# A change to a kernel

A Trainium2 kernel in raw Bass. Each change is traced through the code before it is run; then its result is given, and at the end why.

## The kernel

This version passes the check below. Parts that the changes do not touch are left out, as marked.

~~~python
from contextlib import ExitStack
import concourse.bass as bass
from concourse import mybir
F32 = mybir.dt.float32
BF16 = mybir.dt.bfloat16
I32 = mybir.dt.int32
ALU = mybir.AluOpType
ACT = mybir.ActivationFunctionType
AX = mybir.AxisListType
DVE = mybir.EngineType.DVE
SP = mybir.EngineType.SP
P = 128
J = 4
CHUNK = P * J
W0 = 64
W = 40
PARTS = 3
WP = W * PARTS
WIN_ROWS = WP + 3
REGS = 16
LN_EPS = 1e-5
BANK = 512
def gnn_pair(nc, n_nodes, n_edges, io):
    n_chunks = -(-n_edges // CHUNK)
    last_start = n_edges - CHUNK
    repeated = (n_chunks * CHUNK - n_edges) // J
# ... lines 27 to 30 left out
    columns = padded + W0
    dst_rows = padded + -(-WIN_ROWS // PARTS)
    n_pairs = -(-n_chunks // 2)
    GB = 4
    n_groups = -(-n_blocks // GB)
    blocks_of = [min(GB, n_blocks - GB * g) for g in range(n_groups)]
# ... lines 37 to 43 stand in the diff
        def sb(name, shape, dt=F32):
            return ctx.enter_context(nc.sbuf_tensor(name, shape, dt))
# ... lines 46 to 51 stand in the diff
        gate_h = sums[:, 1, :]
        x_rows = sb("x_rows", [P, n_blocks, P])
        x_rows_flat = x_rows[:, :, :].rearrange("p b f -> p (b f)")
        x1_rows = sb("x1_rows", [P, n_blocks, P])
        h_cols = sb("h_cols", [P, padded])
        ring = sb("ring", [P, 21 * BANK])
        edge_ring = ring[:, 0:V_SLOTS * SUPER * J * P].rearrange("p (s c j f) -> p s c j f", s=V_SLOTS, c=SUPER, j=J)
# ... lines 59 to 66 left out
        chunk_dst = early_temp(row_groups * CHUNK).bitcast(I32).rearrange("p (g e) -> p g e", g=row_groups)
        starts = early_temp(row_groups * P)
# ... lines 69 to 75 left out
        lane_dst = sb("lane_dst", [P, n_chunks, J])
        extent = sb("extent", [P, row_groups, 2])
        widest = sb("widest", [1, 2])
        widest_i = sb("widest_i", [1, 1], I32)
        ident = sb("ident", [P, P])
        ident_b = sb("ident_b", [P, P], BF16)
        ones = sb("ones", [P, P])
        ones_b = sb("ones_b", [P, P], BF16)
# ... lines 84 to 89 stand in the diff
        w_edge = sb("w_edge", [P, P])
        w_glob = sb("w_glob", [64, P])
        glob_col = sb("glob_col", [64, 1])
        glob = sb("glob", [64, PARTS])
        w1 = sb("w1", [P, P])
        we1_src = sb("we1_src", [P, P])
# ... lines 96 to 101 left out
        bias_rest = early_temp(3 * P)[0:PARTS, :].rearrange("p (v f) -> p v f", v=3)
        bias_b = early_temp(PARTS * 3 * P // 2)[0:PARTS, :].bitcast(BF16).rearrange("p (k v f) -> p k v f", k=PARTS, v=3)
        bias_parts = sb("bias_parts", [PARTS, 3, P], BF16)
        inv_count = sb("inv_count", [P, n_blocks])
        wide = {n: sb(n + "_all", [P, P]) for n in ("g1", "bt1", "we2", "g2", "bt2")}
        behind = ring[:, V_SLOTS * SUPER * J * P:]
# ... lines 108 to 115 stand in the diff
        pad_rows = sb("pad_rows", [(dst_rows - padded) * PARTS, P], BF16)
        shift = sb("shift", [P, 1])
        far_dst = sb("far_dst", [P, J])
        far_src = sb("far_src", [P, J], I32)
        far_token = sb("far_token", [P, J], I32)
# ... lines 121 to 128 left out
        def temp(cols, dt=F32, depth=2):
            a = ring[:, at[0]:at[0] + cols * depth]
# ... lines 131 to 133 left out
        GC = GB * P
        pre = temp(GC)
        soft = temp(GC)
        y1 = temp(GC)
        x1_cols = temp(GC)
        z1 = temp(GC)
        rest = temp(GC)
# ... lines 141 to 144 left out
        END_SLOTS = SRC_SLOTS
        mix_rows = x_rows
        src_out = temp(2 * GC, depth=SRC_SLOTS)
        last_z = src_out[:, :, 0:GC]
        last_y = src_out[:, :, GC:2 * GC]
        dst_at = at[0]
# ... lines 151 to 160 stand in the diff
        bank = [ctx.enter_context(nc.psum_tensor(f"bank{i}", [P, BANK], F32)) for i in range(8)]
        const_bank = bank[7]
# ... lines 163 to 168 stand in the diff
                names[name] = sem("s_" + name)
            return names[name]
        def need(eng, name, n):
            if n >= 0:
                eng.wait_ge(done(name), n + 1)
        def loaded(eng, name, n=1):
            eng.wait_ge(done(name), 16 * n)
        def slot_uses(k, slots):
            return (n_groups - k + slots - 1) // slots
        def whole_blocks(g):
            return blocks_of[g] - (1 if g == n_groups - 1 and tail_nodes else 0)
        def out_dmas(k, end):
            return sum((whole_blocks(g) > 0) + (whole_blocks(g) < blocks_of[g]) for g in range(k, end, 2))
        def block_cols(g):
            return slice(g * GC, g * GC + blocks_of[g] * P)
        def chunk_start(c):
            return min(c * CHUNK, last_start)
        edge_rows = io["edge_attr_128"]
        def edges_of(c, n):
            s = chunk_start(c)
            return edge_rows[s:s + n * CHUNK, :].rearrange("(c p j) f -> p c (j f)", c=n, j=J)
# ... lines 190 to 194 left out
        slot_total = [0] * V_SLOTS
        super_ready = []
        for s in range(n_supers):
            slot_total[s % V_SLOTS] += 16 * len(super_loads(s))
            super_ready.append(slot_total[s % V_SLOTS])
        edge_in = [sem(f"s_edge_in{i}") for i in range(V_SLOTS)]
        gather_in = [sem(f"s_gather_in{i}") for i in range(G_SLOTS)]
        window_in = [sem(f"s_window_in{i}") for i in range(Q_SLOTS // Q_BATCH)]
        def window_batch(c):
            k = c // Q_BATCH
# ... lines 205 to 210 stand in the diff
                for out, v, hot in zip(outs, values, hots):
                    last = eng.matmul(out, hot[:, j, :], v[:, j, :], start=(j == 0), stop=(j == J - 1), skip_group_check=True)
            return last
        def edge_counts(eng, out, hots):
            half = hots.bitcast(BF16).rearrange("p c j (w t) -> p c j w t", t=2)
            for j in range(J):
                last = eng.matmul(out, ones_b[:, :], half[:, :, j, :, 1], start=(j == 0), stop=(j == J - 1), skip_group_check=True)
            return last
        def make_onehot(eng, out, dst, rows):
            return eng.tensor_tensor(out, iota1[:, :].unsqueeze(1).to_broadcast([P, rows, W0]),
                                     dst.unsqueeze(2).to_broadcast([P, rows, W0]), ALU.is_equal)
        def make_onehot3(eng, out, dst):
            return eng.tensor_tensor(out, iota3_p.unsqueeze(1).to_broadcast([P, J, WP]),
                                     dst.unsqueeze(2).to_broadcast([P, J, WP]), ALU.is_equal)
        def turn_onehot3(eng, out, hot):
            for j in range(J):
                last = eng.transpose(out[:, j, :], hot[:, j, :], ident_b[:, :])
            return last
        def dst_part(eng, out, hot_t, win):
            for j in range(J):
                last = eng.matmul(out[:, j, :], hot_t[:, j, :], win, start=True, stop=True, skip_group_check=True)
            return last
        def add_src_part(eng, out, rows_):
            return eng.tensor_tensor(out, out, rows_[:, :, 0:P], ALU.add)
        def edge_dots(eng, out, hid):
            for j in range(J):
                last = eng.scalar_tensor_tensor(hid[:, j, :], hid[:, j, :], 0.0, wide["we2"][:, :], ALU.max,
                                                ALU.mult, accum_out=out[:, j:j + 1])
            return last
        def weigh(eng, out, dst, wt):
            for j in range(J):
                last = eng.tensor_scalar(out[:, j, :], iota1_p, dst[:, j:j + 1], wt[:, j:j + 1], ALU.is_equal, ALU.mult)
            return last
        def weighted_sums(eng, out, rows_, hot):
            for j in range(J):
                last = eng.matmul(out, rows_[:, j, P:2 * P], hot[:, j, :], start=(j == 0), stop=(j == J - 1))
            return last
# ... lines 248 to 256 left out
        def further_windows(eng, layer, body):
            width = (W0, W)[layer]
            need(eng, "widest", 0)
            reach_all = eng.value_load(widest_i[0:1, 0:1], min_val=0, max_val=n_nodes - 1)
            with eng.If(reach_all > width - 1):
                count = eng.alloc_register(f"item{layer}")
                eng.reg_mov(count, 0)
                with eng.Fori(0, n_chunks) as c:
                    first = eng.value_load(start_row[0:1, bass.ds(c, 1)], min_val=0, max_val=n_nodes - 1)
                    end = eng.value_load(end_row[0:1, bass.ds(c, 1)], min_val=0, max_val=n_nodes)
                    with eng.If(first + width < end):
                        with eng.Fori(first + width, end, width) as start:
                            eng.reg_add(count, count, 1)
                            body(eng.snap(count, min_val=1, max_val=1 << 20), c, start,
# ... lines 271 to 282 stand in the diff
            return min(2, n_chunks - 2 * q) * W0
        def hot_slots(q):
            first = 2 * (q % HOT_PAIRS)
            return slice(first, first + min(2, n_chunks - 2 * q))
        def pair_bank(q):
            return bank[(2, 3, 6)[q % 3]]
        def pair_out(q):
            return pair_bank(q)[:, 0:4 * W0].rearrange("p (t k w) -> p t k w", t=2, k=2)
        block = ctx.enter_context(nc.Block())
        @block.sync
        def _(eng):
            for g in range(row_groups):
                n = min(P, n_chunks - g * P)
# ... lines 296 to 301 stand in the diff
                    k = c - s * SUPER
                    eng.dma_start(edge_ring[:, s % V_SLOTS, k:k + n, :, :].rearrange("p c j f -> p c (j f)"),
                                  edges_of(c, n)).then_inc(edge_in[s % V_SLOTS], 16)
            def far_edges(item, c, start, first):
                row = eng.value_load(edge_row[0:1, bass.ds(c, 1)], min_val=0, max_val=last_start // J)
# ... lines 307 to 312 left out
            def src_table_out(g):
# ... lines 314 to 316 left out
                eng.dma_start(src_table[g * GC:g * GC + nb * P, :].rearrange("(b p) f -> p b f", p=P),
                              src_out[:, g % SRC_SLOTS, 0:nb * 2 * P].rearrange("p (b f) -> p b f", b=nb)).then_inc(done(f"src_table{g % SRC_SLOTS}"), 16)
            def dst_table_out(g):
                nb = blocks_of[g]
                need(eng, "part2", g)
                eng.dma_start(dst_table[g * GC * PARTS:(g * GC + nb * P) * PARTS, :].rearrange("(b p s) f -> p b (s f)", p=P, s=PARTS),
                              dst_out[:, g % 2, 0:nb * PARTS * P].rearrange("p (b f) -> p b f", b=nb)).then_inc(done(f"dst_table{g % 2}"), 16)
            run_stages(n_groups, [(0, src_table_out), (DST_AT - NORM2_AT - 2, dst_table_out)])
# ... lines 325 to 335 stand in the diff
            def far_window(item, c, start, first):
                row = eng.snap(start * PARTS, min_val=0, max_val=PARTS * n_nodes)
                eng.wait_ge(done("far_acc2"), item)
                eng.dma_start(window[:, 0, :], dst_table[bass.ds(row, WIN_ROWS), :]).then_inc(done("far_window"), 16)
            need(eng, "hidden", n_chunks - 1)
            further_windows(eng, 1, far_window)
            for g in range(n_groups):
# ... lines 343 to 346 left out
                if full:
                    eng.dma_start(io["out"][g * GC:g * GC + full * P, :].rearrange("(b p) f -> p b f", p=P),
# ... lines 349 to 351 left out
            for k in range(2):
                loaded(eng, f"out{k}", out_dmas(k, n_groups))
        @block.gpsimd
        def _(eng):
            eng.memset(ident[:, :], 0.0).then_inc(done("blank"), 1)
            eng.memset(ident_b[:, :], 0.0).then_inc(done("blank"), 1)
            eng.memset(ones[:, :], 1.0)
# ... lines 359 to 362 left out
            eng.iota(iota_i[:, :], pattern=[[1, W], [0, PARTS]], base=0, channel_multiplier=0)
            eng.iota(iota1_i[:, :], pattern=[[1, W0]], base=0, channel_multiplier=0)
            eng.iota(edge_row[:, :], pattern=[[P, n_chunks]], base=0, channel_multiplier=0).then_inc(done("blank"), 1)
            need(eng, "blank", 2)
            for m in (ident, ident_b):
                last = eng.affine_select(out=m[:, :], in_=m[:, :], compare_op=ALU.not_equal, fill=1.0, base=0,
                                         pattern=[[-1, P]], channel_multiplier=1)
            last.then_inc(done("constants"), 1)
# ... lines 371 to 390 left out
            loaded(eng, "small", N_SMALL)
            loaded(eng, "x_rows", 2 if tail_nodes else 1)
            run_stages(n_groups, [(2, residual), (NORM2_AT, gain)])
            loaded(eng, "lane_src")
            for k in range(min(SRC_SLOTS, n_groups)):
                loaded(eng, f"src_table{k}", slot_uses(k, SRC_SLOTS))
            need(eng, "res", n_groups - 1)
            for c in range(n_chunks):
                need(eng, "wsum", c - G_SLOTS)
                if c == own_slots:
                    need(eng, "part2", n_groups - 1)
                for j in range(J):
                    t = c * J + j
                    eng.indirect_dma_start(gathered(c)[:, j, :], None, src_table,
                                           bass.IndirectOffsetOnAxis(ap=lane_src[:, t:t + 1], axis=0)).then_inc(gather_in[c % G_SLOTS], 16)
# ... lines 406 to 411 left out
            need(eng, "wsum", n_chunks - 1)
            further_windows(eng, 1, far_gather)
            need(eng, "acc2_all", 0)
            def apart(g):
                cols = block_cols(g)
                need(eng, "mix_mul", g - 2)
                eng.tensor_tensor(soft[:, g % 2, 0:blocks_of[g] * P], aggr[:, cols], h_cols[:, cols], ALU.subtract).then_inc(done("apart"), 1)
# ... lines 419 to 424 left out
            run_stages(n_groups, [(1, mix_mul), (0, apart)])
            for g in range(n_groups):
# ... lines 427 to 436 left out
        def _(eng):
            def load(dst, src):
                eng.dma_start(dst, src).then_inc(done("small"), 16)
            small = [
# ... lines 441 to 447 left out
                (be2_all[:, :], io["L1_gnn_be2"].rearrange("(a k) -> a k", a=1).partition_broadcast(P)),
                (bias[:, 0, :], io["L1_gnn_b1"].rearrange("(a k) -> a k", a=1).partition_broadcast(PARTS)),
                (bias[:, 1, :], io["L1_gnn_be1"].rearrange("(a k) -> a k", a=1).partition_broadcast(PARTS)),
                (wide["g1"][:, :], io["L1_gnn_g1"].rearrange("(a k) -> a k", a=1).partition_broadcast(P)),
                (wide["bt1"][:, :], io["L1_gnn_bt1"].rearrange("(a k) -> a k", a=1).partition_broadcast(P)),
                (wide["we2"][:, :], io["L1_gnn_We2"].rearrange("k a -> a k").partition_broadcast(P)),
                (wide["g2"][:, :], io["L1_gnn_g2"].rearrange("(a k) -> a k", a=1).partition_broadcast(P)),
                (wide["bt2"][:, :], io["L1_gnn_bt2"].rearrange("(a k) -> a k", a=1).partition_broadcast(P)),
            ]
            assert len(small) == N_SMALL
            for dst, src in small:
                load(dst, src)
# ... lines 460 to 465 stand in the diff
                eng.dma_start(lane_src[:, :], io["src_by_lane"]).then_inc(done("lane_src"), 16)
            eng.preload_act_table_set("natural_log_exp_and_others")
# ... lines 468 to 473 stand in the diff
                if q == max(n_pairs - LATE_PAIRS, 0):
                    late_loads()
                need(eng, "pair_mm", q)
                need(eng, "pair_turn", q - 2)
                r = pair_nodes(q)
                eng.activation(pair_rows[0:r, q % 2, :], bank[q % 2][0:r, 0:P], ACT.Copy).then_inc(done("pair_rows"), 1)
                if q and q % GROUP_EVERY == 0 and q // GROUP_EVERY <= n_groups:
                    xw_out(q // GROUP_EVERY - 1)
            for g in range(min((n_pairs - 1) // GROUP_EVERY, n_groups), n_groups):
                xw_out(g)
            def far_rows(item, c, start, first):
                eng.wait_ge(done("far_mm"), item)
                eng.activation(pair_rows[0:W0, 0, :], pair_sums_of(0), ACT.Copy).then_inc(done("far_rows"), 1)
# ... lines 487 to 508 left out
            def norm1_act(g):
                need(eng, "offset1", g)
                last = None
                for b in range(DVE_BLOCKS, blocks_of[g]):
                    last = eng.activation(x1_rows[:, g * GB + b, :], y1[:, g % 2, b * P:(b + 1) * P], ACT.Identity,
                                          bias=offset[:, g % 2, b:b + 1], scale=rstd[:, g % 2, b:b + 1])
                if last is None:
                    eng.sem_inc(done("norm1_act"), 1)
                else:
                    last.then_inc(done("norm1_act"), 1)
            def x1_turned(g):
# ... lines 520 to 522 left out
                eng.activation(x1_cols[:, g % 2, 0:n], bank[1][:, 0:n], ACT.Copy).then_inc(done("x1_cols"), 1)
            def relu(g):
                nb = blocks_of[g]
                need(eng, "offset", g)
                if g >= SRC_SLOTS:
                    loaded(eng, f"src_table{g % SRC_SLOTS}", g // SRC_SLOTS)
                o = src_out[:, g % SRC_SLOTS, 0:nb * 2 * P].rearrange("p (b f) -> p b f", b=nb)[:, :, P:2 * P]
                eng.activation(o, z1[:, g % 2, 0:nb * P].rearrange("p (b f) -> p b f", b=nb), ACT.Relu).then_inc(done("relu"), 1)
            def h_turned(g):
                n = blocks_of[g] * P
                need(eng, "h_turn", g)
                if g == 0:
                    need(eng, "xw_mm", n_groups - 1)
                eng.activation(h_cols[:, block_cols(g)], bank[3][:, 0:n], ACT.Copy).then_inc(done("h_cols"), 1)
            def src_rows(g):
                nb = blocks_of[g]
                need(eng, "src_mm", g)
                if g >= SRC_SLOTS:
                    loaded(eng, f"src_table{g % SRC_SLOTS}", g // SRC_SLOTS)
                o = src_out[:, g % SRC_SLOTS, 0:nb * 2 * P].rearrange("p (b f) -> p b f", b=nb)[:, :, 0:P]
                eng.activation(o, bank[4][:, 0:nb * P].rearrange("p (b f) -> p b f", b=nb), ACT.Copy).then_inc(done("src_rows"), 1)
            def part(g, k):
                return dst_out[:, g % 2, 0:blocks_of[g] * PARTS * P].rearrange("p (b s f) -> p b s f", s=PARTS, f=P)[:, :, k, :]
            def part0(g):
                nb = blocks_of[g]
                need(eng, "dst_mm", g)
                if g >= 2:
                    loaded(eng, f"dst_table{g % 2}", g // 2)
                eng.activation(part(g, 0), bank[5][:, 0:nb * P].rearrange("p (b f) -> p b f", b=nb), ACT.Copy).then_inc(done("part0"), 1)
            def part1(g):
                nb = blocks_of[g]
                need(eng, "rest", g)
                eng.activation(part(g, 1), rest[:, g % 2, 0:nb * P].rearrange("p (b f) -> p b f", b=nb), ACT.Copy).then_inc(done("part1"), 1)
            run_stages(n_groups, [
                (4, norm1_act), (NORM2_AT + 2, h_turned), (4, x1_turned), (1, softplus),
# ... lines 558 to 567 stand in the diff
                eng.activation(weight[:, c % 4, :], logit[:, c % 4, :], ACT.Sigmoid, bias=be2_all[:, 0:1]).then_inc(done("weight"), 1)
                if c % GROUP_EVERY == GROUP_EVERY // 2 and 0 < c // GROUP_EVERY <= n_groups:
                    gate_h_out(c // GROUP_EVERY - 1)
            def gate_h_out(g):
                need(eng, "gate_h_mm", g)
# ... lines 573 to 584 stand in the diff
            def gate(g):
                n = blocks_of[g] * P
                need(eng, "gate_logit", g)
                eng.activation(pre[:, g % 2, 0:n], pre[:, g % 2, 0:n], ACT.Sigmoid).then_inc(done("gate"), 1)
            def mix_out(g):
                nb = blocks_of[g]
                need(eng, "mix_turn", g)
                eng.activation(mix_rows[:, g * GB:g * GB + nb, :].rearrange("p b f -> p (b f)"), bank[2 + g % 2][:, 0:nb * P],
                               ACT.Copy).then_inc(done("mix_rows"), 1)
            run_stages(n_groups, [(0, gate), (3, mix_out)])
            eng.preload_act_table_set("natural_log_exp_and_others")
            need(eng, "moments3", n_groups - 1)
# ... lines 597 to 600 left out
            def out_norm(g):
                need(eng, "mix_rows", g)
                need(eng, "res2", g - END_SLOTS)
                for b in range(blocks_of[g]):
                    k = g * GB + b
                    last = eng.activation(last_z[:, g % END_SLOTS, b * P:(b + 1) * P], mix_rows[:, k, :], ACT.Identity,
                                          bias=offset_all[:, k:k + 1], scale=rstd_all[:, k:k + 1])
                last.then_inc(done("out_norm"), 1)
            run_stages(n_groups, [
                (2, lambda g: inverse_std(g, "moments4", rstd2, moments2, "rstd4", "out_rows")), (0, out_norm)])
        @block.tensor
        def _(eng):
            need(eng, "constants", 0)
            for g in range(row_groups):
                n = min(P, n_chunks - g * P)
                for k in range(2):
# ... lines 617 to 622 stand in the diff
                       skip_group_check=True).then_inc(done("glob_mm"), 1)
            def xw(g):
                nb = blocks_of[g]
                if g == 0:
                    loaded(eng, "x_cols")
                    need(eng, "bias_parts", 0)
                need(eng, "xw", g - 2)
                for b in range(nb):
                    o = bank[4 + g % 2][:, b * P:(b + 1) * P]
                    n0 = (g * GB + b) * P
                    eng.matmul(o, h_cols[:, n0:n0 + P], w_node[:, :], start=True, stop=False)
                    last = eng.matmul(o, ones_b[0:PARTS, :], bias_parts[:, 2, :], start=False, stop=True)
                last.then_inc(done("xw_mm"), 1)
            def pair_mm(q):
                chunks = range(2 * q, min(2 * q + 2, n_chunks))
                s = 2 * q // SUPER
                if 2 * q % SUPER == 0:
                    eng.wait_ge(edge_in[s % V_SLOTS], super_ready[s])
# ... lines 641 to 643 left out
                edge_sums(eng, [pair_sums_of(c) for c in chunks],
                          [edge_ring[:, s % V_SLOTS, c % SUPER, :, :] for c in chunks],
# ... lines 646 to 648 left out
            def pair_turn(q):
# ... lines 650 to 652 left out
                if q % GROUP_EVERY == GROUP_EVERY - 1 and q // GROUP_EVERY < n_groups:
                    xw(q // GROUP_EVERY)
            run_stages(n_pairs, [(0, pair_mm), (1, pair_turn)])
            for g in range(min(n_pairs // GROUP_EVERY, n_groups), n_groups):
# ... lines 657 to 667 left out
            def per_block(g, out, lhs, rhs, added=None, turn=False):
                for b in range(blocks_of[g]):
                    o = out[:, b * P:(b + 1) * P]
                    if turn:
                        last = eng.transpose(o, lhs(b), ident[:, :])
                    else:
                        last = eng.matmul(o, lhs(b), rhs, start=True, stop=added is None)
                        if added is not None:
                            last = eng.matmul(o, ones_b[0:PARTS, :], bias_parts[:, added, :], start=False, stop=True)
                return last
            def mean_mm(g):
                need(eng, "pre", g - 1)
                for b in range(g * GB, g * GB + blocks_of[g]):
                    last = eng.matmul(count_out[:, b:b + 1], sums[0:1, 1, b * P:(b + 1) * P], ones[0:1, 0:1],
                                      start=True, stop=True, skip_group_check=True)
                last.then_inc(done("count_mm"), 1)
                per_block(g, bank[0], lambda b: sums[:, 0, (g * GB + b) * P:(g * GB + b + 1) * P], w_edge[:, :]).then_inc(done("mean_mm"), 1)
            def x1_turn(g):
# ... lines 686 to 688 left out
                per_block(g, bank[1], lambda b: x1_rows[:, g * GB + b, :], None, turn=True).then_inc(done("x1_turn"), 1)
# ... lines 690 to 693 left out
            def h_turn(g):
                need(eng, "relu", g)
                need(eng, "h_cols", g - 1)
                per_block(g, bank[3], lambda b: src_out[:, g % SRC_SLOTS, b * 2 * P + P:(b + 1) * 2 * P], None, turn=True).then_inc(done("h_turn"), 1)
            def h_block(g, b):
                return h_cols[:, (g * GB + b) * P:(g * GB + b + 1) * P]
            def src_mm(g):
                need(eng, "h_cols", g)
                need(eng, "src_rows", g - 1)
                per_block(g, bank[4], lambda b: h_block(g, b), we1_src[:, :]).then_inc(done("src_mm"), 1)
            def dst_mm(g):
                need(eng, "rest", g - 1)
                per_block(g, bank[5], lambda b: h_block(g, b), we1_dst[:, :], added=1).then_inc(done("dst_mm"), 1)
            run_stages(n_groups, [
# ... lines 708 to 738 stand in the diff
                eng.wait_ge(done("far_weigh"), item)
                weighted_sums(eng, window_out(0), gathered(0), weighted[:, 0, :, :]).then_inc(done("far_wsum"), 1)
            further_windows(eng, 1, far)
            need(eng, "acc2_all", 0)
            def gate_mm(g):
                n = blocks_of[g] * P
                need(eng, "gate_logit", g - 2)
                eng.matmul(bank[g % 2][:, 0:n], wg_a[:, :], aggr[:, block_cols(g)], start=True, stop=True).then_inc(done("gate_mm"), 1)
            def mix_turn(g):
                need(eng, "mix", g)
                need(eng, "mix_rows", g - 2)
                per_block(g, bank[2 + g % 2], lambda b: aggr[:, (g * GB + b) * P:(g * GB + b + 1) * P], None, turn=True).then_inc(done("mix_turn"), 1)
            run_stages(n_groups, [(0, gate_mm), (3, mix_turn)])
        @block.vector
        def _(eng):
            own = done("dve")
            made = [0]
            def step(ins):
                made[0] += 1
                ins.then_inc(own, 1)
# ... lines 759 to 764 stand in the diff
            for g in range(row_groups):
                n = min(P, n_chunks - g * P)
                for k, op in enumerate((ALU.min, ALU.max)):
                    last = eng.tensor_reduce(extent[0:n, g, k:k + 1], chunk_dst[0:n, g, :], AX.X, op)
            last.then_inc(done("extent"), 1)
            need(eng, "extent", 0)
            need(eng, "constants", 0)
            for g in range(row_groups):
                n = min(P, n_chunks - g * P)
                for k in range(2):
                    if g:
                        eng.wait_ge(done("extent_mm"), 2 * (g - 1) + k + 1)
                    eng.tensor_scalar(diag[0:n, k, 0:n], ident[0:n, 0:n], extent[0:n, g, k:k + 1], None, ALU.mult).then_inc(done("diag"), 1)
            eng.wait_ge(done("extent_mm"), 2 * row_groups)
            low, high = bank[4][:, 0:n_chunks], bank[5][:, 0:n_chunks]
# ... lines 780 to 783 left out
            step(eng.tensor_tensor(reach[0:1, 0:n_chunks], high[0:1, :], starts[0:1, 0:n_chunks], ALU.subtract))
# ... lines 785 to 787 left out
            loaded(eng, "lane_dst_i")
            step(eng.tensor_copy(lane_dst[:, :, :], lane_dst_i[:, :, :]))
            step(eng.tensor_tensor(lane_dst[:, :, :], lane_dst[:, :, :],
                                   starts[:, 0:n_chunks].unsqueeze(2).to_broadcast([P, n_chunks, J]), ALU.subtract))
            if repeated:
                step(eng.memset(lane_dst[0:repeated, n_chunks - 1, :], -1.0))
            loaded(eng, "small", N_SMALL)
            eng.tensor_copy(glob[:, :], glob_col[:, 0:1].to_broadcast([64, PARTS])).then_inc(done("glob"), 1)
            need(eng, "glob_mm", 0)
            step(eng.tensor_copy(bias[:, 2, :], bank[4][0:PARTS, 0:P]))
            step(eng.tensor_copy(bias_b[:, 0, :, :], bias[:, :, :]))
            step(eng.tensor_tensor(bias_rest[:, :, :], bias[:, :, :], bias_b[:, 0, :, :], ALU.subtract))
            step(eng.tensor_copy(bias_b[:, 1, :, :], bias_rest[:, :, :]))
            step(eng.tensor_tensor(bias_b[:, 2, :, :], bias_rest[:, :, :], bias_b[:, 1, :, :], ALU.subtract))
            step(eng.tensor_scalar(bias_parts[:, :, :], bias_b[:, 0, :, :], ident[0:PARTS, 0:1], None, ALU.mult))
            for k in range(1, PARTS):
                step(eng.scalar_tensor_tensor(bias_parts[:, :, :], bias_b[:, k, :, :], ident[0:PARTS, k:k + 1],
                                              bias_parts[:, :, :], ALU.mult, ALU.add))
# ... lines 806 to 812 stand in the diff
                            lane_dst[:, 2 * q:end, :].rearrange("p c j -> p (c j)"), (end - 2 * q) * J).then_inc(done("hot"), 1)
            def acc(q):
                nonlocal regs
                need(eng, "pair_turn", q)
                for c in range(2 * q, min(2 * q + 2, n_chunks)):
# ... lines 818 to 820 left out
                    add_window(eng, sums[:, :, :], regs[c % REGS], W0, pair_out(q)[:, :, c % 2, :]).then_inc(done("acc"), 1)
            run_stages(n_pairs, [(0, hot), (3, acc)])
            def far_item(item, c, start, first, width, dst_out_):
# ... lines 824 to 828 left out
                eng.tensor_scalar(dst_out_, lane_dst[:, bass.ds(c, 1), :].rearrange("p a j -> p (a j)"), shift[:, 0:1], None, ALU.subtract)
                eng.drain()
            def far_sums(item, c, start, first):
                far_item(item, c, start, first, W0, far_dst[:, :])
                make_onehot(eng, onehot[:, 0, :, :], far_dst[:, :], J).then_inc(done("far_hot"), 1)
                eng.wait_ge(done("far_turn0"), item)
                add_window(eng, sums[:, :, :], start, W0, pair_out(0)[:, :, 0, :]).then_inc(done("far_acc"), 1)
# ... lines 836 to 840 left out
            def pre_(g):
# ... lines 842 to 848 left out
                for b in range(blocks_of[g]):
                    k = g * GB + b
                    last = eng.scalar_tensor_tensor(pre[:, g % 2, b * P:(b + 1) * P], bank[0][:, b * P:(b + 1) * P],
                                                    inv_count[:, k:k + 1], x1_rows[:, k, :], ALU.mult, ALU.add)
                last.then_inc(done("pre"), 1)
# ... lines 854 to 865 left out
            def bn_moments(g, y, st, out, name):
                nb = blocks_of[g]
                for b in range(nb):
                    last = eng.bn_stats(st[:, g % 2, b, :], y[:, b * P:(b + 1) * P])
                last.then_inc(done(name + "_stats"), 1)
                need(eng, name + "_stats", g)
                for b in range(nb):
                    last = eng.bn_aggr(out[:, b, :], st[:, g % 2, b, :])
                last.then_inc(done(name), 1)
# ... lines 875 to 877 left out
            def normalize(g, out, y, rs, mom, blocks=GB):
                for b in range(min(blocks, blocks_of[g])):
                    last = eng.tensor_scalar(out(b), y[:, b * P:(b + 1) * P], mom[:, g % 2, b, 0:1], rs[:, g % 2, b:b + 1], ALU.subtract, ALU.mult)
                return last
# ... lines 882 to 895 left out
            def rest_(g):
# ... lines 897 to 901 left out
                eng.tensor_tensor(r, bank[5][:, 0:nb * P].rearrange("p (b f) -> p b f", b=nb), three[:, :, 0, :], ALU.subtract).then_inc(done("rest"), 1)
            def part2(g):
# ... lines 904 to 907 left out
                eng.tensor_tensor(three[:, :, 2, :], r, three[:, :, 1, :], ALU.subtract).then_inc(done("part2"), 1)
            run_stages(n_groups, [
                (4, norm1), (1, pre_), (2, soft_sum), (3, moments1_), (NORM2_AT, norm2), (5, moments2_),
                (DST_AT + 1, rest_), (DST_AT + 2, part2)])
            need(eng, "mean_mm", n_groups - 1)
            step(eng.memset(aggr, 0.0))
            def x1_offset(g):
                nb = blocks_of[g]
# ... lines 916 to 926 stand in the diff
                add_src_part(eng, hidden(c), gathered(c)).then_inc(done("hidden_sum"), 1)
            def logits(c):
                need(eng, "hidden_sum", c)
                need(eng, "weight", c - 4)
                edge_dots(eng, logit[:, c % 4, :], hidden(c)).then_inc(done("logit"), 1)
            def weigh_(c):
                need(eng, "weight", c)
                need(eng, "wsum", c - 3)
                weigh(eng, weighted[:, c % 3, :, :], lane_dst[:, c, :], weight[:, c % 4, :]).then_inc(done("weigh"), 1)
            def acc2(c):
                nonlocal regs
                if c % REGS == 0:
                    regs = load_starts(start_row, c, DVE)
# ... lines 940 to 951 stand in the diff
                eng.wait_ge(done("far_gather"), item * (16 * J))
                add_src_part(eng, hidden(0), gathered(0))
                eng.drain()
                edge_dots(eng, logit[:, 0, :], hidden(0)).then_inc(done("far_logit"), 1)
                eng.wait_ge(done("far_weight"), item)
                weigh(eng, weighted[:, 0, :, :], far_dst[:, :], weight[:, 0, :]).then_inc(done("far_weigh"), 1)
                eng.wait_ge(done("far_wsum"), item)
                add_window(eng, aggr, start, W, window_out(0)).then_inc(done("far_acc2"), 1)
                eng.wait_ge(done("far_acc2"), item + 1)
            need(eng, "acc2", n_chunks - 1)
# ... lines 962 to 965 left out
            def gate_logit(g):
                n = blocks_of[g] * P
                need(eng, "gate_mm", g)
                need(eng, "gate_h", g)
                need(eng, "mix_mul", g - 2)
                eng.tensor_tensor(pre[:, g % 2, 0:n], bank[g % 2][:, 0:n], gate_h[:, block_cols(g)], ALU.add).then_inc(done("gate_logit"), 1)
# ... lines 972 to 979 left out
            run_stages(n_groups, [(0, gate_logit), (2, mix), (4, moments3)])
# ... lines 981 to 985 left out
            def out_rows(g):
                need(eng, "rstd4", g)
                if g >= 2:
                    loaded(eng, f"out{g % 2}", out_dmas(g % 2, g))
                normalize(g, lambda b: y1[:, g % 2, b * P:(b + 1) * P], last_y[:, g % END_SLOTS, :], rstd2, moments2).then_inc(done("out_rows"), 1)
# ... lines 991 to 996 stand in the diff
def run_stages(n, stages):
    for t in range(n + max(d for d, _ in stages)):
        for d, f in stages:
            if 0 <= t - d < n:
                f(t - d)
def kernel(**inputs):
# ... lines 1003 to 1007 left out
    def by_chunk(a):
        whole = (n_edges - 1) // CHUNK * CHUNK
        return np.concatenate([a[:whole], a[n_edges - CHUNK:]]).reshape(-1, CHUNK)
# ... lines 1011 to 1022 left out
    for name, a in arrays.items():
        io[name] = nc.dram_tensor("in_" + name, a.shape, mybir.dt.from_np(a.dtype), kind="ExternalInput").ap()
    io["out"] = nc.dram_tensor("out_rows", (n_nodes, P), F32, kind="ExternalOutput").ap()
# ... lines 1026 to 1028 left out
~~~

## The check

Each version is built for the chip and then run in the instruction-level simulator with its race detector on. The run must end, and the outputs must be finite and agree with the reference within bounds. A version can fail by a data race, a semaphore race, a deadlock, NaN or inf, wrong values, a read of memory that it has not written, or a refusal by the build. The simulator fills memory that was never written with NaN and refuses most reads of bytes that still belong to an earlier tile. The race detector takes semaphore waits and drains, with what follows from them, as order. Queue order serves between TensorE's matmuls and transposes, except in the row-tile case below; on another engine it does not order a compute instruction's write after an earlier compute instruction's read, whatever the distance. It also counts as data races, when nothing orders them, two engines on one PSUM bank and 32-partition quadrant, reads included; two matmuls from different row tiles of one tiling mode into one bank and quadrant; and two Pool instructions in which different Q7 cores both read or both write the same 16 partitions, the cores being counted from each operand's start partition. A wait on an engine's compute instruction covers its earlier compute instructions. Most reads of SBUF or PSUM bytes last written under another tensor's name are refused, padding included.

## Change 1, to the kernel above

~~~diff
--- before.py
+++ after.py
@@ -37,7 +37,8 @@
     row_groups = -(-n_chunks // P)
     SUPER = 2
     n_supers = -(-n_chunks // SUPER)
-    V_SLOTS, G_SLOTS, Q_SLOTS, Q_BATCH = 8, 15, 16, 4
+    V_SLOTS, G_SLOTS, Q_SLOTS, Q_BATCH = 8, 12, 16, 4
+    R_SLOTS, R_BATCH, T_SLOTS = 3, 4, 4
     SRC_SLOTS, HOT_PAIRS = 3, 3
     ctx = ExitStack()
     with ctx:
@@ -46,6 +47,7 @@
         def sem(name):
             return ctx.enter_context(nc.semaphore(name))
         src_table = nc.dram_tensor("src_table", (padded, 2 * P), F32).ap()
+        rel_table = nc.dram_tensor("rel_table", (n_chunks, CHUNK), BF16).ap()
         dst_table = nc.dram_tensor("dst_table", (dst_rows * PARTS, P), BF16).ap()
         sums = sb("sums", [P, 2, columns])
         aggr = sums[:, 0, :]
@@ -84,6 +86,7 @@
         iota_i = sb("iota_i", [P, WP], I32)
         iota1_i = sb("iota1_i", [P, W0], I32)
         iota1 = sb("iota1", [P, W0])
+        iota3_row = sb("iota3_row", [1, WP])
         eps = sb("eps", [P, 1])
         half = sb("half", [P, 1])
         w_node = sb("w_node", [P, P])
@@ -108,8 +111,9 @@
         hot_cols = 2 * HOT_PAIRS * J * W0
         onehot = behind[:, 0:hot_cols].rearrange("p (c j w) -> p c j w", c=2 * HOT_PAIRS, j=J)
         pair_rows = behind[:, hot_cols:hot_cols + 2 * P].rearrange("p (q f) -> p q f", q=2)
-        onehot3 = sb("onehot3", [P, 3, J, WP], BF16)
-        onehot3_t = sb("onehot3_t", [WP, 2, J, P], BF16)
+        far_onehot3 = sb("far_onehot3", [P, J, WP], BF16)
+        onehot3_t = sb("onehot3_t", [WP, T_SLOTS, J, P], BF16)
+        row_node = sb("row_node", [WP, 1])
         logit = sb("logit", [P, 4, J])
         weight = sb("weight", [P, 4, J])
         weighted = sb("weighted", [P, 3, J, W])
@@ -151,10 +155,12 @@
         dst_out = temp(GC * PARTS // 2, BF16)
         SLOT = J * 2 * P
         own_slots = min(G_SLOTS, n_blocks * P // SLOT)
-        ring_slots = list(range(0, 12 * GC, SLOT)) + list(range(12 * GC, dst_at, SLOT))
+        ring_slots = list(range(R_SLOTS * SLOT, 12 * GC, SLOT)) + list(range(12 * GC, dst_at, SLOT))
         gather_slots = [x_rows_flat[:, i * SLOT:(i + 1) * SLOT] for i in range(own_slots)] + \
             [ring[:, a:a + SLOT] for a in ring_slots]
         assert len(gather_slots) >= G_SLOTS
+        rel = ring[0:WP, 0:R_SLOTS * SLOT].bitcast(BF16).rearrange("w (s c e) -> w s c e", s=R_SLOTS, c=R_BATCH)
+        rel_out = x_rows_flat[:, 0:row_groups * CHUNK // 2].bitcast(BF16).rearrange("p (g e) -> p g e", g=row_groups)
         window = ring[0:WIN_ROWS, dst_at:dst_at + Q_SLOTS * P // 2].bitcast(BF16).rearrange("w (q f) -> w q f", q=Q_SLOTS)
         def gathered(c):
             return gather_slots[c % G_SLOTS].rearrange("p (j f) -> p j f", j=J)
@@ -163,6 +169,7 @@
         iota3_p = const_bank[:, 0:WP]
         iota1_p = const_bank[:, 128:128 + W]
         count_out = const_bank[:, 256:256 + n_blocks]
+        row_node_p = const_bank[0:WP, 500:501]
         names = {}
         def done(name):
             if name not in names:
@@ -205,6 +212,7 @@
             n = Q_SLOTS // Q_BATCH
             loads = sum(min(Q_BATCH, n_chunks - b * Q_BATCH) for b in range(k % n, k + 1, n))
             return window_in[k % n], 16 * loads
+        rel_in = [sem(f"s_rel_in{i}") for i in range(R_SLOTS)]
         GROUP_EVERY = 8
         def edge_sums(eng, outs, values, hots):
             for j in range(J):
@@ -271,12 +279,11 @@
                                  first)
         def w1_bank(g):
             return bank[2 + 4 * (g % 2)]
-        def turned(c):
-            return bank[c % 2][0:WP, 0:J * P // 2].bitcast(BF16).rearrange("w (j e) -> w j e", j=J)
+        far_turned = bank[1][0:WP, 0:J * P // 2].bitcast(BF16).rearrange("w (j e) -> w j e", j=J)
         def hidden(c):
-            return bank[2 + c % 2][:, :].rearrange("p (j f) -> p j f", j=J)
+            return bank[c % 4][:, :].rearrange("p (j f) -> p j f", j=J)
         def window_out(c):
-            return bank[4 + c % 2][:, 0:W]
+            return bank[4 + c % 2][:, c // 2 % 2 * W0:c // 2 % 2 * W0 + W]
         def pair_sums_of(c):
             return bank[c // 2 % 2][c % 2 * W0:(c % 2 + 1) * W0, 0:P]
         def pair_nodes(q):
@@ -296,6 +303,11 @@
                 eng.dma_start(chunk_dst[0:n, g, :], io["dst_by_chunk"][g * P:g * P + n, :]).then_inc(done("chunk_dst"), 16)
             eng.dma_start(lane_dst_i[:, :, :], io["dst_by_lane"]).then_inc(done("lane_dst_i"), 16)
             for s in range(n_supers):
+                if s == min(V_SLOTS, n_supers - 1):
+                    need(eng, "rel", 0)
+                    for g in range(row_groups):
+                        n = min(P, n_chunks - g * P)
+                        eng.dma_start(rel_table[g * P:g * P + n, :], rel_out[0:n, g, :]).then_inc(done("rel_table"), 16)
                 if s >= V_SLOTS:
                     need(eng, "pair_mm", (s - V_SLOTS + 1) * SUPER // 2 - 1)
                 for c, n in super_loads(s):
@@ -325,11 +337,17 @@
             need(eng, "pad_rows", 0)
             eng.dma_start(dst_table[padded * PARTS:dst_rows * PARTS, :], pad_rows[:, :]).then_inc(done("dst_table_pad"), 16)
             loaded(eng, "dst_table_pad")
+            loaded(eng, "rel_table", row_groups)
             for k in range(2):
                 loaded(eng, f"dst_table{k}", slot_uses(k, 2))
             for c in range(n_chunks):
                 if c % REGS == 0:
                     regs = load_starts(start3_row, c, SP)
+                if c % R_BATCH == 0:
+                    n = min(R_BATCH, n_chunks - c)
+                    need(eng, "hot_t", c - (R_SLOTS - 1) * R_BATCH - 1)
+                    eng.dma_start(rel[:, c // R_BATCH % R_SLOTS, 0:n, :].rearrange("w c e -> w (c e)"),
+                                  rel_table[c:c + n, :].rearrange("c e -> (c e)").partition_broadcast(WP)).then_inc(rel_in[c // R_BATCH % R_SLOTS], 16)
                 if c % Q_BATCH == 0:
                     need(eng, "hidden", c - Q_SLOTS + Q_BATCH - 1)
                 eng.dma_start(window[:, c % Q_SLOTS, :], dst_table[bass.ds(regs[c % REGS], WIN_ROWS), :]).then_inc(window_batch(c)[0], 16)
@@ -460,6 +478,7 @@
             need(eng, "zeroed", 0)
             eng.dma_start(h_cols[:, 0:n_nodes], io["x_t"]).then_inc(done("x_cols"), 16)
             def late_loads():
+                loaded(eng, "rel_table", row_groups)
                 eng.dma_start(x_rows[:, 0:full_blocks, :], io["x"][0:full_blocks * P, :].rearrange("(b p) f -> p b f", p=P)).then_inc(done("x_rows"), 16)
                 if tail_nodes:
                     eng.dma_start(x_rows[0:tail_nodes, full_blocks, :], io["x"][full_blocks * P:n_nodes, :]).then_inc(done("x_rows"), 16)
@@ -468,6 +487,8 @@
             def xw_out(g):
                 nb = blocks_of[g]
                 need(eng, "xw_mm", g)
+                if g == 0:
+                    need(eng, "rel", 0)
                 eng.activation(x1_rows[:, g * GB:g * GB + nb, :].rearrange("p b f -> p (b f)"),
                                bank[4 + g % 2][:, 0:nb * P], ACT.Copy).then_inc(done("xw"), 1)
             for q in range(n_pairs):
@@ -558,10 +579,6 @@
                 (3, lambda g: inverse_std(g, "moments1", rstd, moments, "rstd1", "norm1")),
                 (NORM2_AT + 3, src_rows), (DST_AT + 1, part0), (DST_AT + 2, part1), (NORM2_AT + 1, relu),
                 (5, lambda g: inverse_std(g, "moments2", rstd2, moments2, "rstd2", "norm2"))])
-            def hot_turned(c):
-                need(eng, "hot_turn", c)
-                need(eng, "hidden", c - 2)
-                eng.activation(onehot3_t[:, c % 2, :, :], turned(c), ACT.Copy).then_inc(done("hot_t"), 1)
             def edge_weight(c):
                 need(eng, "logit", c)
                 need(eng, "weigh", c - 4)
@@ -573,12 +590,12 @@
                 if g == 0:
                     need(eng, "count_mm", n_groups - 1)
                 eng.activation(gate_h[:, block_cols(g)], bank[6][:, 0:blocks_of[g] * P], ACT.Identity, bias=bg_col[:, 0:1]).then_inc(done("gate_h"), 1)
-            run_stages(n_chunks, [(1, hot_turned), (3, edge_weight)])
+            run_stages(n_chunks, [(0, edge_weight)])
             for g in range(min(max(n_chunks - 1 - GROUP_EVERY // 2, 0) // GROUP_EVERY, n_groups), n_groups):
                 gate_h_out(g)
             def far(item, c, start, first):
                 eng.wait_ge(done("far_turn"), item)
-                eng.activation(onehot3_t[:, 0, :, :], turned(0), ACT.Copy).then_inc(done("far_hot_t"), 1)
+                eng.activation(onehot3_t[:, 0, :, :], far_turned, ACT.Copy).then_inc(done("far_hot_t"), 1)
                 eng.wait_ge(done("far_logit"), item)
                 eng.activation(weight[:, 0, :], logit[:, 0, :], ACT.Sigmoid, bias=be2_all[:, 0:1]).then_inc(done("far_weight"), 1)
             further_windows(eng, 1, far)
@@ -617,6 +634,9 @@
                     need(eng, "diag", 2 * g + k)
                     eng.matmul(bank[4 + k][:, g * P:g * P + n], ones[0:n, :], diag[0:n, k, 0:n],
                                start=True, stop=True, skip_group_check=True).then_inc(done("extent_mm"), 1)
+            need(eng, "iota3", 0)
+            eng.matmul(row_node_p, iota3_row[0:1, :], ones[0:1, 0:1], start=True, stop=True,
+                       skip_group_check=True).then_inc(done("row_node_mm"), 1)
             loaded(eng, "small", N_SMALL)
             need(eng, "glob", 0)
             eng.matmul(bank[4][0:PARTS, 0:P], glob[:, :], w_glob[:, :], start=True, stop=True,
@@ -708,31 +728,27 @@
                 (4, x1_turn), (5, w1_mm), (0, mean_mm), (NORM2_AT + 2, src_mm), (NORM2_AT + 1, h_turn), (DST_AT, dst_mm)])
             need(eng, "rest", n_groups - 1)
             need(eng, "src_rows", n_groups - 1)
-            def hot_turn(c):
-                need(eng, "hot3", c)
-                need(eng, "hot_t", c - 2)
-                turn_onehot3(eng, turned(c), onehot3[:, c % 3, :, :]).then_inc(done("hot_turn"), 1)
             def hidden_mm(c):
                 need(eng, "hot_t", c)
-                need(eng, "logit", c - 2)
+                need(eng, "logit", c - 4)
                 if c % Q_BATCH == 0:
                     eng.wait_ge(*window_batch(c))
-                dst_part(eng, hidden(c), onehot3_t[:, c % 2, :, :], window[0:WP, c % Q_SLOTS, :]).then_inc(done("hidden"), 1)
+                dst_part(eng, hidden(c), onehot3_t[:, c % T_SLOTS, :, :], window[0:WP, c % Q_SLOTS, :]).then_inc(done("hidden"), 1)
             def wsum(c):
                 need(eng, "weigh", c)
-                need(eng, "acc2", c - 2)
+                need(eng, "acc2", c - 4)
                 weighted_sums(eng, window_out(c), gathered(c), weighted[:, c % 3, :, :]).then_inc(done("wsum"), 1)
                 if c % GROUP_EVERY == GROUP_EVERY - 1 and c // GROUP_EVERY < n_groups:
                     gate_h_mm(c // GROUP_EVERY)
             def gate_h_mm(g):
                 need(eng, "gate_h", g - 1)
                 eng.matmul(bank[6][:, 0:blocks_of[g] * P], wg_h[:, :], h_cols[:, block_cols(g)], start=True, stop=True).then_inc(done("gate_h_mm"), 1)
-            run_stages(n_chunks, [(0, hot_turn), (2, hidden_mm), (5, wsum)])
+            run_stages(n_chunks, [(1, hidden_mm), (6, wsum)])
             for g in range(min(n_chunks // GROUP_EVERY, n_groups), n_groups):
                 gate_h_mm(g)
             def far(item, c, start, first):
                 eng.wait_ge(done("far_hot3"), item)
-                turn_onehot3(eng, turned(0), onehot3[:, 0, :, :]).then_inc(done("far_turn"), 1)
+                turn_onehot3(eng, far_turned, far_onehot3[:, :, :]).then_inc(done("far_turn"), 1)
                 eng.wait_ge(done("far_hot_t"), item)
                 eng.wait_ge(done("far_window"), item * 16)
                 dst_part(eng, hidden(0), onehot3_t[:, 0, :, :], window[0:WP, 0, :]).then_inc(done("far_hidden"), 1)
@@ -759,6 +775,7 @@
                 eng.wait_ge(own, made[0])
             need(eng, "blank", 2)
             step(eng.tensor_copy(iota1[:, :], iota1_i[:, :]))
+            eng.tensor_copy(iota3_row[:, :], iota_i[0:1, :]).then_inc(done("iota3"), 1)
             eng.tensor_copy(iota3_p, iota_i[:, :])
             step(eng.tensor_copy(iota1_p, iota1_i[:, 0:W]))
             loaded(eng, "chunk_dst", row_groups)
@@ -806,7 +823,18 @@
             eng.sem_inc(done("bias_parts"), 1)
             need(eng, "zeroed", 0)
             regs = None
+            def relative_rows():
+                need(eng, "row_node_mm", 0)
+                eng.tensor_copy(row_node[:, :], row_node_p)
+                for g in range(row_groups):
+                    n = min(P, n_chunks - g * P)
+                    last = eng.tensor_scalar(rel_out[0:n, g, :].rearrange("c (j p) -> c j p", j=J),
+                                             chunk_dst[0:n, g, :].rearrange("c (p j) -> c j p", j=J),
+                                             extent[0:n, g, 0:1], None, ALU.subtract)
+                last.then_inc(done("rel"), 1)
             def hot(q):
+                if q == REL_AT:
+                    relative_rows()
                 need(eng, "pair_mm", q - HOT_PAIRS)
                 end = min(2 * q + 2, n_chunks)
                 make_onehot(eng, onehot[:, hot_slots(q), :, :].rearrange("p c j w -> p (c j) w"),
@@ -916,11 +944,15 @@
                 need(eng, "x1_turn", g)
                 x = x1_rows[:, g * GB:g * GB + nb, :]
                 eng.tensor_tensor(x, x, wide["bt2"][:, :].unsqueeze(1).to_broadcast([P, nb, P]), ALU.add).then_inc(done("x1_offset"), 1)
-            def hot3(c):
+            def hot_t(c):
                 if c % GROUP_EVERY == GROUP_EVERY - 1 and c // GROUP_EVERY < n_groups:
                     x1_offset(c // GROUP_EVERY)
-                need(eng, "hot_turn", c - 3)
-                make_onehot3(eng, onehot3[:, c % 3, :, :], lane_dst[:, c, :]).then_inc(done("hot3"), 1)
+                k = c // R_BATCH
+                if c % R_BATCH == 0:
+                    eng.wait_ge(rel_in[k % R_SLOTS], 16 * (k // R_SLOTS + 1))
+                need(eng, "hidden", c - T_SLOTS)
+                eng.tensor_scalar(onehot3_t[:, c % T_SLOTS, :, :].rearrange("w j e -> w (j e)"), rel[:, k % R_SLOTS, c % R_BATCH, :],
+                                  row_node[:, 0:1], None, ALU.is_equal).then_inc(done("hot_t"), 1)
             def src_part(c):
                 need(eng, "hidden", c)
                 eng.wait_ge(gather_in[c % G_SLOTS], 16 * J * (c // G_SLOTS + 1))
@@ -940,12 +972,12 @@
                 need(eng, "wsum", c)
                 need(eng, "acc2", c - 1)
                 add_window(eng, aggr, regs[c % REGS], W, window_out(c)).then_inc(done("acc2"), 1)
-            run_stages(n_chunks, [(0, hot3), (4, weigh_), (3, src_part), (3, logits), (6, acc2)])
+            run_stages(n_chunks, [(0, hot_t), (5, weigh_), (3, src_part), (3, logits), (8, acc2)])
             for g in range(min(n_chunks // GROUP_EVERY, n_groups), n_groups):
                 x1_offset(g)
             def far(item, c, start, first):
                 far_item(item, c, start, first, W, far_dst[:, :])
-                make_onehot3(eng, onehot3[:, 0, :, :], far_dst[:, :]).then_inc(done("far_hot3"), 1)
+                make_onehot3(eng, far_onehot3[:, :, :], far_dst[:, :]).then_inc(done("far_hot3"), 1)
                 eng.wait_ge(done("far_token"), item)
                 eng.tensor_copy(far_src[:, :], lane_src[:, bass.ds(c * J, J)]).then_inc(done("far_src"), 1)
                 eng.wait_ge(done("far_hidden"), item)
@@ -991,6 +1023,7 @@
             run_stages(n_groups, [(2, out_rows), (1, moments4)])
 N_SMALL = 18
 LATE_PAIRS = 10
+REL_AT = 2
 NORM2_AT = 6
 DST_AT = 10
 DVE_BLOCKS = 2
~~~

### Trace

1. Hunks, in order.
- `G_SLOTS` goes from 15 to 12; new `R_SLOTS, R_BATCH, T_SLOTS = 3, 4, 4`.
- New DRAM `rel_table`, bf16.
- New `iota3_row` [1, 120].
- `onehot3` becomes `far_onehot3`; `onehot3_t` gets 4 slots; new `row_node`.
- `ring_slots` start at 3072; `rel` takes ring columns 0..3071; `rel_out` aliases the start of `x_rows`.
- `row_node_p` is bank 7, column 500, partitions 0..119.
- New semaphores `rel_in0..2`.
- `far_turned` sits in bank 1; `hidden(c)` in bank `c % 4`; `window_out(c)` takes two column ranges in each of banks 4 and 5.
- Sync stores `rel_table`, then broadcasts batches into `rel`.
- Scalar waits on `rel_table` in `late_loads` and on `rel` in `xw_out(0)`; `hot_turned` goes.
- Tensor gains the `row_node_p` matmul and loses `hot_turn`; `hidden_mm` waits on `logit` c-4, `wsum` on `acc2` c-4; delays become 1 and 6.
- Vector gains the `iota3_row` copy, `relative_rows` at q = 2 and `hot_t`; delays become 0, 5, 3, 3, 8.

2. Banks 4 and 5 in the chunk loop. Writer on TensorE: `weighted_sums(eng, window_out(c), ...)` after `need(eng, "weigh", c)` and `need(eng, "acc2", c - 4)`. Reader on VectorE: `add_window(eng, aggr, regs[c % REGS], W, window_out(c))` after `need(eng, "wsum", c)`. Placement: c = 0 bank 4 columns 0..39, c = 1 bank 5 columns 0..39, c = 2 bank 4 columns 64..103, c = 3 bank 5 columns 64..103, c = 4 bank 4 columns 0..39 again. All use 128 partitions, hence all four quadrants. The c-4 wait protects the bytes. The earlier `acc2`, c-2 wait protected the bank. Is `wsum(c)` still ordered against `acc2(c-2)`, which reads the same bank?

3. VectorE's order at tick t is `hot_t(t)`, `weigh_(t-5)`, `src_part(t-3)`, `logits(t-3)`, `acc2(t-8)`. `weigh_(c)` falls at tick c+5, before `acc2(c-3)` of that tick, so the `weigh` wait covers `acc2` only up to c-4. With numbers: `weigh_(2)` is at tick 7 and `acc2(0)` at tick 8, and `need(eng, "acc2", -2)` emits nothing. `wsum(2)` therefore does not follow `acc2(0)` by its own waits.

4. Earlier waits on TensorE. Tick t issues `hidden_mm(t-1)`, then `wsum(t-6)`, so `wsum(2)` at tick 8 follows `hidden_mm(7)`. That waits on `hot_t` 7 (VectorE tick 7, first item) and `logit` 3 (tick 6). Both precede `acc2(0)` at tick 8. The `window_in` DMAs wait on `hidden` c-13, further back, and `gate_h_mm` first comes at c = 7. Nothing places `acc2(0)` before `wsum(2)`.

5. The opposite order. `acc2(0)` waits on `wsum` 0 only. Before it at tick 8 stand `hot_t(8)` waiting on `hidden` 4, `weigh_(3)` waiting on `wsum` 0 and `weight` 3, and `src_part(5)` waiting on `hidden` 5. `hidden_mm(5)` is at TensorE tick 6, before `wsum(0)`. The gather for chunk 5 has `need(eng, "wsum", c - G_SLOTS)` with a negative index. ScalarE's `weight` 3 follows `logit` 3 only. So `acc2(0)` is not after `wsum(2)` either. A middle trip repeats it: `wsum(40)` writes bank 4 columns 0..39, covered up to `acc2(36)`, while `acc2(38)` reads columns 64..103, covered up to `wsum(37)` by `weigh_(41)`'s `wsum` 38 wait at most. The last chunk is alike. The body of `add_window` is left out, but the call passes it `window_out(c)` as the source. The Trainium skill, page "PSUM — Partial Sum Buffer", states that two engines on one bank and quadrant collide even on disjoint columns. This is an unordered bank conflict.

6. `row_node_p` in bank 7. The matmul waits on `iota3` and on `diag`. VectorE wrote `iota3_p` and `iota1_p` into bank 7 before the `diag` instructions, so the `diag` wait covers those writes. The copy to `row_node` follows `need(eng, "row_node_mm", 0)`. `start=True` clears bits, not data, so the iota columns survive. Columns 256 onward hold `count_out`, below 500 unless `n_blocks` exceeds 244; the size is left out. Later `count_mm` writes follow VectorE work after q = 2 only through waits in left-out lines.

7. `rel_out`. VectorE writes it, sync reads it after `need(eng, "rel", 0)`, and the `x_rows` load follows `loaded(eng, "rel_table", row_groups)`. It is a view of `x_rows`, one tensor name. Deadlock question: sync stalls at s = 8 on `rel`, raised at `hot(2)` before its `pair_mm` wait. `hot(0)` and `hot(1)` need no matmul, and `acc` starts at tick 3. `row_node_mm` precedes `glob_mm` on TensorE and needs only `constants`, `diag` and `iota3`. No cycle forms. `xw_out(0)` waits on `rel` before overwriting `x1_rows`; where `early_temp` places `chunk_dst` is left out.

8. Values. `rel` holds dst minus the chunk minimum, permuted to (j p), compared with `row_node`, which is 0,0,0,1,1,1 up to 39. Integers below 256 are exact in bf16, and larger ones round to 256 or more, so no false match arises. Repeated edges of the last chunk now match, but `weigh` uses `lane_dst`, set to -1 for them. Whether `starts` equals `extent[:, :, 0]` sits in left-out lines.

9. `rel` ring. Columns 0..3071 formerly served as `pre`, `soft` and `y1`. Sync's first load follows the `dst_table` completions, which follow `part2` of the last group, and that comes after the first-phase VectorE work. Refill at c = 12 waits on `hot_t` 3, the last reader of slot 0. `hot_t(12)` waits on `rel_in0` at 16 · 2 = 32, the second load. One load per slot is in flight. Slot count: `ring_slots` loses three entries and `G_SLOTS` loses three, so the assertion holds.

10. `hidden(c)` and `onehot3_t`. `hidden_mm(c)` waits on `logit` c-4, the last VectorE access to bank `c % 4`. `hot_t(c)` waits on `hidden` c-4, the reader of its slot. Cycle check: `hidden_mm(7)` needs VectorE tick 7, whose earlier waits are `hidden` 3 and, from `weigh_(1)`, none on `wsum`. `wsum(c)` at TensorE tick c+6 needs VectorE tick c+5, whose `weigh_` needs `wsum` c-3, already issued. Progress holds. Banks 0 and 1 from the first phase were released through `rest`, later in VectorE's order than `pre_`, and through `src_rows`, later than `x1_turned` on ScalarE.

11. Far path. `far_turned` in bank 1 no longer coincides with `hidden(0)`, now bank 0. The removed `hot_turn` and `hot_turned` took their waits on `hot3`, `hot_t`, `hot_turn` and `hidden` c-2 with them; steps 9 and 10 cover the replacements.

12. Weighing. The steps before the chunk loop close on printed waits, with some lines left out, and space growth is about 1 KiB per partition. The conflict of steps 2 to 5 is unordered on every schedule, from `wsum(2)` against `acc2(0)` on bank 4 onward. The forecast is a data race, reported as a PSUM bank conflict between TensorE and VectorE.

Verdict before the run: it fails with a data race (chance of passing: 4 in 100).

### Result

The version failed with a data race.

~~~text
PsumBankConflict: PSUM bank conflict (core 0): DVE READ(bank4) and the earlier PE WRITE(bank4) both use PSUM bank 4, partitions 0-31, and nothing orders them: the earlier instruction is PE instruction #3137 and engine DVE is only synchronized with PE instructions through #3121.
Prior Instruction I-16173 :  PE Matmult out=[dt.float32@bank4_set+64:[[512, 128], [1, 40]]] in=[dt.float32@weighted_set+440:[[480, 128], [1, 40]], dt.float32@x_rows_set+2944:[[6272, 128], [1, 128]]] start_tensor_calc=False stop_tensor_calc=True tile_size=(128, 128) tile_position=(0, 0)  update:S[s_wsum]++1
Current Instruction I-25808 : DVE TensorTensor out=[dt.float32@sums_set:R[DVE_tmp_25811][[12672, 128], [1, 40]]] in=[dt.float32@sums_set:R[DVE_tmp_25811][[12672, 128], [1, 40]], dt.float32@bank4_set:[[512, 128], [1, 40]]] op=AluOpType.add  update:S[s_acc2]++1
~~~

## Trying a fix

Steps 2 to 5 found this. PE #3137 closes `wsum(2)` (bank 4, +64); the DVE read at bank 4 is `acc2(0)`; #3121, sixteen matmuls earlier, closes `wsum(0)`. The `acc2` c-4 wait set it off; c-2 restores order per bank, since no four banks are free.

~~~diff
--- before.py
+++ after.py
@@ -737,5 +737,5 @@
             def wsum(c):
                 need(eng, "weigh", c)
-                need(eng, "acc2", c - 4)
+                need(eng, "acc2", c - 2)
                 weighted_sums(eng, window_out(c), gathered(c), weighted[:, c % 3, :, :]).then_inc(done("wsum"), 1)
                 if c % GROUP_EVERY == GROUP_EVERY - 1 and c // GROUP_EVERY < n_groups:
~~~

`wsum(c)` now follows `acc2(c-2)`, the last reader of its bank, and `acc2(c)` follows `wsum(c)`. The wait at TensorE tick c+6 needs VectorE tick c+6, whose `hidden` c+3, `weight` c+1 at most and `wsum` c-2 are already reachable, so no deadlock forms. `gate_h_mm` adds no cycle. No space changes. The remaining risk is a later fault in the gather ring, the far path or left-out lines, which the first stop may have hidden. Chance of passing: 82 in 100.

The patched version passed the check.

The run confirms that the c-2 wait removes the reported conflict and that no deadlock follows in the simulator; the patched version was not run on a chip. The patch cures the fault. It gives up the added slack between `wsum` and `acc2`, so the second column range in `window_out` no longer serves a purpose. Listing `acc2` ahead of `weigh_` with delay 7 would likely order the pair through `weigh`; no run tested that.

## Why change 1 failed

The deciding rule is that two engines on one PSUM bank and quadrant need an order even where their columns are disjoint; it comes from the Trainium skill, "PSUM — Partial Sum Buffer". Before the change, the `acc2` wait matched the two-bank rotation and so covered the whole bank. A chip would be harmed too where the accesses overlap in time: that page reports error status 1004 and wrong data for colliding reads.

The trace in hindsight. Steps 2 to 5 decided it. Step 5 has one false statement: "covered up to `wsum(37)`" is wrong, since `acc2(38)` waits on `wsum` 38 itself, still short of `wsum(40)`. Step 6 is false in "only through waits in left-out lines": sync issues the edge loads from `s == min(V_SLOTS, n_supers - 1)` onward after `need(eng, "rel", 0)`, and `pair_mm` waits on `edge_in`, so printed lines place `count_mm` after the copy out of `row_node_p`. Step 11 is false in "no longer coincides": before the change `turned(0)` was in bank 0 and `hidden(0)` in bank 2, so they never shared a bank. The growth that step 12 puts at about 1 KiB is 612 bytes per partition (5540 against 4928). Steps 5 (`add_window`), 6, 7, 8 and 9 (where `temp` starts in the ring) rested on left-out lines. The message confirms that `add_window` reads the bank. The patched version keeps `row_node_p`, `rel_out` and the `rel` ring and passed, which settles those doubts for the simulator only.

To carry over. When a change packs several rotating PSUM outputs into one bank and lengthens the writer's wait, check that the wait reaches the last reader of the bank and quadrant on another engine, not only the last reader of the same columns.
